# Rescheduling of the side work in the attention phase: deferred vector-engine subtractions and shifted slots for queries, normalised blocks, logits and gate stages

A Trainium2 kernel in raw Bass, reviewed for correctness before it was run.

## The reference

~~~python
import numpy as np
import jax
import jax.numpy as jnp
def _softmax(x, axis=-1):
    return jax.nn.softmax(x, axis=axis)
def _gelu(x):
    return jax.nn.gelu(x, approximate=True)
def _silu(x):
    return jax.nn.silu(x)
def _sigmoid(x):
    return jax.nn.sigmoid(x)
def _layernorm(x, axis=-1, eps=1e-05):
    m = jnp.mean(x, axis=axis, keepdims=True)
    v = jnp.var(x, axis=axis, keepdims=True)
    return (x - m) / jnp.sqrt(v + eps)
def _scatter_add(tgt, idx, src, axis=0):
    return tgt.at[idx].add(src)
def _segment_sum(src, seg, n):
    return jax.ops.segment_sum(src, seg, n)
kernel_name = 'mk_macaron_d1_jaxref_r8_69a994'
def setup_inputs(seed: int=0):
    np.random.seed(seed)
    _w = jnp.asarray
    def _L0_attn_setup():
        import jax, jax.numpy as jnp
        import numpy as np
        EMBED_DIM = 128
        LAMBDA_INIT = 0.8
        EPS = 1e-05
        key = jax.random.key(seed)
        ks = jax.random.split(key, 8)
        D = EMBED_DIM
        x = jax.random.normal(ks[0], (4, 256, D), dtype=jnp.float32)
        s = 1.0 / np.sqrt(D)
        w_q12 = jax.random.uniform(ks[1], (D, 2 * D), jnp.float32, -s, s)
        w_k12 = jax.random.uniform(ks[2], (D, 2 * D), jnp.float32, -s, s)
        w_v = jax.random.uniform(ks[3], (D, D), jnp.float32, -s, s)
        lambda_q1 = 0.1 * jax.random.normal(ks[4], (D,), jnp.float32)
        lambda_k1 = 0.1 * jax.random.normal(ks[5], (D,), jnp.float32)
        lambda_q2 = 0.1 * jax.random.normal(ks[6], (D,), jnp.float32)
        lambda_k2 = 0.1 * jax.random.normal(ks[7], (D,), jnp.float32)
        return {'x': x, 'w_q12': w_q12, 'w_k12': w_k12, 'w_v': w_v, 'lambda_q1': lambda_q1, 'lambda_k1': lambda_k1, 'lambda_q2': lambda_q2, 'lambda_k2': lambda_k2}
    _L0_attn_in = _L0_attn_setup()
    def _L0_ffn_setup():
        import jax, jax.numpy as jnp
        import numpy as np
        DIM = 128
        INTER = 128
        E = 8
        TOPK = 2
        ROUTE_SCALE = 1.0
        SHARED_INTER = 256
        B, S = (4, 256)
        def _moe_forward(x, gate_w, gate_b, w1, b1, w3, b3, w2, b2, ws1, bs1, ws3, bs3, ws2, bs2):
            Bq, Sq, D = x.shape
            xt = x.reshape(-1, D)
            logits = (xt @ gate_w.T + gate_b).astype(jnp.float32)
            scores = jax.nn.softmax(logits, axis=-1)
            top_w, top_i = jax.lax.top_k(scores, TOPK)
            weights = (top_w * ROUTE_SCALE).astype(x.dtype)
            gate_dense = jnp.sum(jax.nn.one_hot(top_i, E, dtype=x.dtype) * weights[..., None], axis=1)
            def expert(w1e, b1e, w3e, b3e, w2e, b2e):
                h = jax.nn.silu(xt @ w1e.T + b1e) * (xt @ w3e.T + b3e)
                return h @ w2e.T + b2e
            outs = jax.vmap(expert)(w1, b1, w3, b3, w2, b2)
            y = jnp.einsum('etd,te->td', outs, gate_dense)
            z = jax.nn.silu(xt @ ws1.T + bs1) * (xt @ ws3.T + bs3) @ ws2.T + bs2
            return (y + z).reshape(Bq, Sq, D)
        key = jax.random.key(seed)
        ks = jax.random.split(key, 10)
        def w(k, shape, scale=0.02):
            return jax.random.normal(k, shape, jnp.float32) * scale
        return {'x': jax.random.normal(ks[0], (B, S, DIM), jnp.float32), 'gate_w': w(ks[1], (E, DIM)), 'gate_b': jnp.zeros((E,), jnp.float32), 'w1': w(ks[2], (E, INTER, DIM)), 'b1': jnp.zeros((E, INTER), jnp.float32), 'w3': w(ks[3], (E, INTER, DIM)), 'b3': jnp.zeros((E, INTER), jnp.float32), 'w2': w(ks[4], (E, DIM, INTER)), 'b2': jnp.zeros((E, DIM), jnp.float32), 'ws1': w(ks[5], (SHARED_INTER, DIM)), 'bs1': jnp.zeros((SHARED_INTER,), jnp.float32), 'ws3': w(ks[6], (SHARED_INTER, DIM)), 'bs3': jnp.zeros((SHARED_INTER,), jnp.float32), 'ws2': w(ks[7], (DIM, SHARED_INTER)), 'bs2': jnp.zeros((DIM,), jnp.float32)}
    _L0_ffn_in = _L0_ffn_setup()
    _d = {'L0_attn_x': _L0_attn_in['x'], 'L0_attn_w_q12': _L0_attn_in['w_q12'], 'L0_attn_w_k12': _L0_attn_in['w_k12'], 'L0_attn_w_v': _L0_attn_in['w_v'], 'L0_attn_lambda_q1': _L0_attn_in['lambda_q1'], 'L0_attn_lambda_k1': _L0_attn_in['lambda_k1'], 'L0_attn_lambda_q2': _L0_attn_in['lambda_q2'], 'L0_attn_lambda_k2': _L0_attn_in['lambda_k2'], 'L0_ffn_gate_w': _L0_ffn_in['gate_w'], 'L0_ffn_gate_b': _L0_ffn_in['gate_b'], 'L0_ffn_w1': _L0_ffn_in['w1'], 'L0_ffn_b1': _L0_ffn_in['b1'], 'L0_ffn_w3': _L0_ffn_in['w3'], 'L0_ffn_b3': _L0_ffn_in['b3'], 'L0_ffn_w2': _L0_ffn_in['w2'], 'L0_ffn_b2': _L0_ffn_in['b2'], 'L0_ffn_ws1': _L0_ffn_in['ws1'], 'L0_ffn_bs1': _L0_ffn_in['bs1'], 'L0_ffn_ws3': _L0_ffn_in['ws3'], 'L0_ffn_bs3': _L0_ffn_in['bs3'], 'L0_ffn_ws2': _L0_ffn_in['ws2'], 'L0_ffn_bs2': _L0_ffn_in['bs2']}
    _x0 = _d['L0_attn_x']
    _d['L0_attn_x'] = jax.random.normal(jax.random.fold_in(jax.random.key(seed), 1), (1, 2048, 128), dtype=_x0.dtype)
    del _x0
    return _d
def reference(L0_attn_x, L0_attn_w_q12, L0_attn_w_k12, L0_attn_w_v, L0_attn_lambda_q1, L0_attn_lambda_k1, L0_attn_lambda_q2, L0_attn_lambda_k2, L0_ffn_gate_w, L0_ffn_gate_b, L0_ffn_w1, L0_ffn_b1, L0_ffn_w3, L0_ffn_b3, L0_ffn_w2, L0_ffn_b2, L0_ffn_ws1, L0_ffn_bs1, L0_ffn_ws3, L0_ffn_bs3, L0_ffn_ws2, L0_ffn_bs2):
    def _L0_attn_ref(x, w_q12, w_k12, w_v, lambda_q1, lambda_k1, lambda_q2, lambda_k2):
        import jax, jax.numpy as jnp
        import numpy as np
        EMBED_DIM = 128
        LAMBDA_INIT = 0.8
        EPS = 1e-05
        D = x.shape[-1]
        scale = D ** (-0.25)
        q12 = jnp.einsum('bsd,de->bse', x, w_q12)
        k12 = jnp.einsum('bsd,de->bse', x, w_k12)
        q1, q2 = jnp.split(q12, 2, axis=-1)
        k1, k2 = jnp.split(k12, 2, axis=-1)
        v = jnp.einsum('bsd,de->bse', x, w_v)
        attn1 = jnp.einsum('bqd,bkd->bqk', q1, k1) * scale
        attn2 = jnp.einsum('bqd,bkd->bqk', q2, k2) * scale
        lam1 = jnp.exp(jnp.sum(lambda_q1 * lambda_k1))
        lam2 = jnp.exp(jnp.sum(lambda_q2 * lambda_k2))
        lam_full = lam1 - lam2 + LAMBDA_INIT
        diff = jax.nn.softmax(attn1, axis=-1) - lam_full * jax.nn.softmax(attn2, axis=-1)
        out = jnp.einsum('bqk,bkd->bqd', diff, v)
        rms = jnp.sqrt(jnp.mean(out * out, axis=-1, keepdims=True) + EPS)
        return out / rms * (1.0 - LAMBDA_INIT)
    def _L0_ffn_ref(x, gate_w, gate_b, w1, b1, w3, b3, w2, b2, ws1, bs1, ws3, bs3, ws2, bs2):
        import jax, jax.numpy as jnp
        import numpy as np
        DIM = 128
        INTER = 128
        E = 8
        TOPK = 2
        ROUTE_SCALE = 1.0
        SHARED_INTER = 256
        B, S = (4, 256)
        def _moe_forward(x, gate_w, gate_b, w1, b1, w3, b3, w2, b2, ws1, bs1, ws3, bs3, ws2, bs2):
            Bq, Sq, D = x.shape
            xt = x.reshape(-1, D)
            logits = (xt @ gate_w.T + gate_b).astype(jnp.float32)
            scores = jax.nn.softmax(logits, axis=-1)
            top_w, top_i = jax.lax.top_k(scores, TOPK)
            weights = (top_w * ROUTE_SCALE).astype(x.dtype)
            gate_dense = jnp.sum(jax.nn.one_hot(top_i, E, dtype=x.dtype) * weights[..., None], axis=1)
            def expert(w1e, b1e, w3e, b3e, w2e, b2e):
                h = jax.nn.silu(xt @ w1e.T + b1e) * (xt @ w3e.T + b3e)
                return h @ w2e.T + b2e
            outs = jax.vmap(expert)(w1, b1, w3, b3, w2, b2)
            y = jnp.einsum('etd,te->td', outs, gate_dense)
            z = jax.nn.silu(xt @ ws1.T + bs1) * (xt @ ws3.T + bs3) @ ws2.T + bs2
            return (y + z).reshape(Bq, Sq, D)
        return _moe_forward(x, gate_w, gate_b, w1, b1, w3, b3, w2, b2, ws1, bs1, ws3, bs3, ws2, bs2)
    x = L0_attn_x
    x = x + 0.5 * _L0_ffn_ref(_layernorm(x, axis=-1), L0_ffn_gate_w, L0_ffn_gate_b, L0_ffn_w1, L0_ffn_b1, L0_ffn_w3, L0_ffn_b3, L0_ffn_w2, L0_ffn_b2, L0_ffn_ws1, L0_ffn_bs1, L0_ffn_ws3, L0_ffn_bs3, L0_ffn_ws2, L0_ffn_bs2)
    x = x + _L0_attn_ref(_layernorm(x, axis=-1), L0_attn_w_q12, L0_attn_w_k12, L0_attn_w_v, L0_attn_lambda_q1, L0_attn_lambda_k1, L0_attn_lambda_q2, L0_attn_lambda_k2)
    x = x + 0.5 * _L0_ffn_ref(_layernorm(x, axis=-1), L0_ffn_gate_w, L0_ffn_gate_b, L0_ffn_w1, L0_ffn_b1, L0_ffn_w3, L0_ffn_b3, L0_ffn_w2, L0_ffn_b2, L0_ffn_ws1, L0_ffn_bs1, L0_ffn_ws3, L0_ffn_bs3, L0_ffn_ws2, L0_ffn_bs2)
    return x
_drawn_inputs = setup_inputs
def setup_inputs(seed=0):
    import zlib
    import numpy as np
    out = dict(_drawn_inputs(seed))
    spreads = {'L0_ffn_gate_b': (0.0, 0.577),
     'L0_ffn_b1': (0.0, 0.8),
     'L0_ffn_b3': (0.0, 0.8),
     'L0_ffn_b2': (0.0, 0.363),
     'L0_ffn_bs1': (0.0, 0.8),
     'L0_ffn_bs3': (0.0, 0.8),
     'L0_ffn_bs2': (0.0, 0.1)}
    factors = {'L0_attn_lambda_q1': 8.0,
     'L0_attn_lambda_q2': 6.757,
     'L0_attn_lambda_k2': 3.026,
     'L0_ffn_gate_w': 3.004,
     'L0_ffn_w1': 8.0,
     'L0_ffn_w3': 8.0,
     'L0_ffn_w2': 8.0,
     'L0_ffn_ws1': 6.398,
     'L0_ffn_ws3': 6.324,
     'L0_ffn_ws2': 5.778}
    for name, (base, spread) in spreads.items():
        noise = np.random.default_rng([zlib.crc32(name.encode()), seed]).standard_normal(out[name].shape)
        drawn = base * np.exp(spread * noise) if base else spread * noise
        out[name] = jnp.asarray(drawn.astype(out[name].dtype))
    for name, factor in factors.items():
        out[name] = (out[name] * factor).astype(out[name].dtype)
    return out
~~~

## The kernel before

This version passed the check below.

Parts that the change does not touch are left out, as marked.

~~~python
from contextlib import ExitStack
import concourse.bass as bass
from concourse import mybir
from concourse.alu_op_type import AluOpType as ALU
F32 = mybir.dt.float32
F32R = mybir.dt.float32r
ACT = mybir.ActivationFunctionType
AX_X = mybir.AxisListType.X
P = 128
TOP = 2
def macaron(nc, x_in, w_units, cols_in, gate_b, b2_rows, attn_w, lambdas, out):
    T, D = x_in.shape
    E = gate_b.shape[1]
    NT = T // P
    BT = 4
    BLK = BT * P
    NB = NT // BT
    NU = w_units.shape[1] // (3 * P)
    NSH = NU - E
    GT_ = 2
    GRP = GT_ * P
    NG = NT // GT_
    CH = BLK
    NCH = T // CH
    HALF = T // 2
    assert D == P and T == NB * BLK and NCH == 4 and NB * 2 == NG
    SCALE = float(D) ** -0.25
    EPS = 1e-5
    LAMBDA_INIT = 0.8
    LAG = 3
    HR = 4
    WR = 3
    WCH = 2
    NWC = NU // WCH
    ONE, LOW = 2 * E, 32
    GR = LOW + E + 1
    BHI, BLO = 2 * E + 1, E + 1
    with ExitStack() as ctx:
        def sb(name, shape, dt=F32):
            return ctx.enter_context(nc.sbuf_tensor(name, shape, dt))
        def sem(name):
            return ctx.enter_context(nc.semaphore(name))
        WORD = 4
        ARENA = (5 * 2 * BT * GRP + (2 * HR + WR + 1) * BLK + 3 * T) * WORD
# ... lines 45 to 69 left out
        CONSTS = {"exponent": -0.5, "1/D": 1.0 / D, "EPS": EPS}
# ... lines 71 to 92 left out
        r1 = sb("r1", [P, NT])
        neg_c = sb("neg_c", [P, 2])
        def at(name, shape, word, dt=F32):
            size = 1
            for k in shape[1:]:
                size *= k
            assert (word + size) * WORD <= ARENA
            return nc.alloc_sbuf_tensor_at(name, shape, dt, offset=ARENA0 + word * WORD), word + size
        dt_parts, w = at("dt_parts", [P, 5, 2, BT, GRP], 0, F32R)
        h_ring, w = at("h_ring", [P, HR, 2, BLK], w, F32R)
        gated_ring, w = at("gated_ring", [P, WR, BLK], w)
        out_s, w = at("out_s", [P, BLK], w)
        p_rows, _ = at("p_rows", [P, 3, T], w)
        silu_ring, w = at("silu_ring", [P, 2, BLK], w)
        prod_ring, w = at("prod_ring", [P, 2, BLK], w)
# ... lines 108 to 117 left out
        h_low = lambda u: h_ring[:, u % HR, 1, :]
        silu_s = lambda u: silu_ring[:, u % 2, :]
        prod_s = lambda u: prod_ring[:, u % 2, :]
        gated = lambda u: gated_ring[:, u % WR, :]
        slots = [ctx.enter_context(nc.psum_tensor(f"slot{i}", [P, 2 * BLK], F32)) for i in range(2)]
        bank = {i: ctx.enter_context(nc.psum_tensor(f"bank{i}", [P, BLK], F32)) for i in range(4, 8)}
        single = bank[7]
        ps_h1 = lambda u: slots[0][:, (u % 2) * BLK:(u % 2 + 1) * BLK]
        ps_h3 = lambda u: slots[1][:, (u % 2) * BLK:(u % 2 + 1) * BLK]
        out_bank = lambda b: 4 + b % 2
        gate_bank = lambda ph, b: 5 if (ph, b) == (2, 0) else 7
        FFN_TURN, SIDE_TURN = 6, 5
        dt_bank = lambda c: 4 + 2 * (c % 2)
        score_chunk = lambda c: slots[c // 2][:, (c % 2) * CH:(c % 2 + 1) * CH]
        EXPS = 3
        dt_chunk = lambda g, c: NCH if c == NCH - 1 and g % 2 else c
        x_in_s = [sem(f"x_in{b}") for b in range(NB)]
        w_in_s = [sem(f"w_in{c}") for c in range(NWC)]
        aw_in_s, cols_in_s, gb_in_s, b2_in_s, lam_in_s = (sem(n) for n in ("aw_in", "cols_in", "gb_in", "b2_in", "lam_in_s"))
        out_stored = sem("out_stored")
        pool_const = sem("pool_const")
        w_high_done, w_low_done = sem("w_high_done"), sem("w_low_done")
        gw_high_done, gw_low_done = sem("gw_high_done"), sem("gw_low_done")
        aw_high_done, aw_low_done = sem("aw_high_done"), sem("aw_low_done")
        b2_high_done, b2_low_done = sem("b2_high_done"), sem("b2_low_done")
        turn_full, logits_read = sem("turn_full"), sem("logits_read")
        ve_ready, rstd_ready, xn_ready = sem("ve_ready"), sem("rstd_ready"), sem("xn_ready")
        xt_high_done, xt_low_done = sem("xt_high_done"), sem("xt_low_done")
        z_ready, ez_done, gate_rows_ready, gates_t_done = (sem(n) for n in ("z_ready", "ez_done", "gate_rows_ready", "gates_t_done"))
        h1_full, h3_full, gb_full = sem("h1_full"), sem("h3_full"), sem("gb_full")
        silu_done, prod_done, gated_done = sem("silu_done"), sem("prod_done"), sem("gated_done")
# ... lines 149 to 154 left out
        lam_ready, lam_exp = sem("lam_ready"), sem("lam_exp")
        scores_full, exp_done, neg_m_ready = (sem(n) for n in ("scores_full", "exp_done", "neg_m_ready"))
        neg_c_ready, scaled_done, diff0_ready, diff1_ready = (sem(n) for n in ("neg_c_ready", "scaled_done", "diff0_ready", "diff1_ready"))
        dt_high_done, dt_low_done = sem("dt_high_done"), sem("dt_low_done")
        o_full, o_s_done, o_tok_done, ssq_done = (sem(n) for n in ("o_full", "o_s_done", "o_tok_done", "ssq_done"))
# ... lines 160 to 164 left out
        XT = (0, 1, 0)
# ... lines 166 to 168 left out
        BATCHES = [(0, 0, BT), (0, BT, BT), (0, 2 * BT, 2 * BT), (2, 0, 2 * BT), (2, 2 * BT, 2 * BT)]
        STAGES = 20
        logits_no = lambda ph, b: (ph // 2) * NB + b
        def released(kind, *at):
            if kind == "xt":
                return xt_low_done, norm_no(*at) + 1
            if kind == "logits":
                return logits_read, logits_no(*at) + 1
            if kind == "gates":
                return gates_t_done, (at[0] // 2) * NB + at[1] + 1
            if kind == "out":
                return ffn_added, (at[0] // 2) * NB + at[1] + 1
            if kind == "dt":
                return dt_low_done, NCH * at[0] + at[1] + 1
            done = {"a": a_low_done, "v": v_low_done, "q": q_low_done, "o": o_tok_done}[kind]
            return done, (at[0] if at else 0) + 1
        def turned_behind(t, f):
            d = t - 2 + f
            return d, ((2 * (1 - f), 2 * (1 - f) + 1) if 0 <= d < NT else ())
        def attention_side(t, f):
            if (t, f) == (0, 0):
                yield "v", NB - 1
            if t % 2 == 1 and f == 0 and (t + 1) // 2 < NG:
                yield "q", (t + 1) // 2
            g, r = divmod(2 * t + f - 10, 4)
            for kind, at in (("o", 0), ("add_a", 1), ("add_b", 2)):
                gg = g if r == at else -1
                if 0 <= gg < NG:
                    yield kind, gg
            b, r = divmod(2 * t + f - 16, 8)
            for kind, at in (("norm_a", 0), ("norm_b", 1), ("xt", 2), ("logits", 3)):
                if r == at and 0 <= b < NB:
                    yield kind, 2, b
            first = 2 * t + f - 27
            if first == 0:
                yield "stages", 3, 0, 2
                yield "exp", 3
            if 1 <= first <= 3:
                yield "stages", 3, 6 * first - 4, 6 * first + 2
            if first == 4:
                yield "gates", 2, 0
                yield "gates", 2, 1
        def side(ph, s):
            if ph == 0:
                for k, lo, hi, at in ((0, 2, 10, 0), (0, 10, STAGES, 1), (1, 2, 7, 6), (1, 7, 12, 7),
                                      (1, 12, 17, 8), (1, 17, STAGES, 9), (2, 2, 5, 11), (2, 5, 8, 12),
                                      (2, 8, 11, 13), (2, 11, 14, 14), (2, 14, 17, 15), (2, 17, STAGES, 16)):
                    if s == at:
                        yield "stages", k, lo, hi
                if s in (1, 3, 5):
                    yield "weights", (s + 3) // 2
                if s == 4:
                    yield "lambda_sums",
                if s == 12:
                    yield "attention_weights",
                if s == 20:
                    yield "a",
                for kind, at in (("norm_a", 0), ("norm_b", 1), ("xt", 2), ("logits", 3)):
                    bb, rr = divmod(s - at, 2)
                    if rr == 0 and 1 <= bb < NB:
                        yield kind, 0, bb
                for k, at in ((1, 5), (2, 10)):
                    if s == at:
                        yield "stages", k, 0, 2
                        yield "exp", k
                for b, at in enumerate((1, 9, 17, 18)):
                    if s == at:
                        yield "gates", 0, b
            if ph == 2:
                if s <= 11:
                    t, f = divmod(2 * NT + s, 2)
                    yield "attention", t, f
                if s == 12:
                    yield "stages", 4, 0, 2
                    yield "exp", 4
                if 13 <= s <= 18:
                    yield "stages", 4, 3 * (s - 13) + 2, 3 * (s - 13) + 5
                if s in (19, 20):
                    yield "gates", 2, s - 17
            for kind, at in (("out", 0), ("norm_a", 1), ("norm_b", 2), ("xt", 3)):
                b, r = divmod(s - NU - LAG - at, NU)
                if r == 0 and 0 <= b < NB and (at == 0 or ph == 0):
                    yield (kind, ph, b) if at == 0 else (kind, 1, b)
            if ph == 0:
                if s in (40, 41, 44):
                    yield "v", (40, 41, 44).index(s)
                if s == 42:
                    yield "q", 0
        FFN_STEPS = {0: NB * NU + LAG + 3, 2: NB * NU + LAG + 1}
        block = ctx.enter_context(nc.Block())
        @block.tensor
        def _(pe):
            last_use = {}
            def bank_free(i):
                if i in last_use:
                    pe.wait_ge(*released(*last_use[i]))
            def use(i, *name):
                bank_free(i)
                use_at[name] = len(use_at), i
                last_use[i] = name
                return bank[i]
            def three(o_ap, stationary, moving, start=True, stop=True):
                (sh, sl), (mh, ml) = stationary, moving
                nc.tensor.matmul(o_ap, sh, mh, start=start, stop=False)
                nc.tensor.matmul(o_ap, sl, mh, start=False, stop=False)
                return nc.tensor.matmul(o_ap, sh, ml, start=False, stop=stop)
            def turn(ps, src, n):
                for j in range(n):
# ... lines 277 to 281 left out
            def xt_parts(ph, a, n):
                return xt_high[XT[ph]][:, a:a + n], xt_low[XT[ph]][:, a:a + n]
            def side_work(i, kind, *at):
                if kind == "xt":
                    ps = use(i, "xt", *at)
                    pe.wait_ge(xn_ready, norm_no(*at) + 1)
# ... lines 288 to 335 left out
            def ffn(ph):
                for s in range(FFN_STEPS[ph]):
                    b, e = divmod(s, NU)
                    n = unit_no(ph, s)
                    if s < NB * NU:
# ... lines 341 to 345 left out
                        if ph == 2 and s < 2:
                            pe.wait_ge(exp_done, EXPS * 2 * NT - 2 + s)
                        elif n >= 2:
                            pe.wait_ge(silu_done, n - 1)
                        three(ps_h1(n), (w_high[:, e, 0, :], w_low[:, e, 0, :]), xt_block).then_inc(h1_full, 1)
                        if ph == 2 and s < 2:
                            pe.wait_ge(exp_done, EXPS * 2 * NT)
                        elif n >= 2:
                            pe.wait_ge(prod_done, n - 1)
                        three(ps_h3(n), (w_high[:, e, 1, :], w_low[:, e, 1, :]), xt_block).then_inc(h3_full, 1)
                        if e >= NSH:
# ... lines 357 to 363 left out
                            if (ph, b, e) == (2, 1, NSH):
                                pe.wait_ge(o_s_done, NG)
                            if g:
                                pe.wait_ge(gated_done, g)
# ... lines 368 to 393 left out
            def scores(t, h):
                g = (t // GT_) % 2
                a = h * GRP + (t % GT_) * P
                if h == 0 and t % GT_ == 0:
                    pe.wait_ge(q_high_done, t // GT_ + 1)
                    pe.wait_ge(q_low_done, t // GT_ + 1)
                for c in range(NCH):
                    if c < EXPS and 2 * t + h >= 1:
                        pe.wait_ge(exp_done, EXPS * (2 * t + h - 1) + c + 1)
                    if (t, h, c) == (0, 0, 2):
                        side_work(FFN_TURN, "xt", 1, NB - 1)
                    if (t, h, c) == (0, 0, 3):
                        wait_xt(1, NB - 1)
                    three(score_chunk(c), (q_high[:, g, a:a + P], q_low[:, g, a:a + P]),
                          xt_parts(1, c * CH, CH)).then_inc(scores_full, 1)
            def times_v(g, c):
                if c == 0:
# ... lines 411 to 416 left out
                pe.wait_ge(dt_low_done, NCH * (GT_ * g + 1) + c + 1)
                for j in range(BT):
                    k = BT * c + j
                    last = three(single[:, 0:GRP], (v_high[:, k, :], v_low[:, k, :]),
                                 (dt_parts[:, dt_chunk(g, c), 0, j, :], dt_parts[:, dt_chunk(g, c), 1, j, :]),
                                 start=(k == 0), stop=(k == NT - 1))
                if c == NCH - 1:
                    last.then_inc(o_full, 1)
            def attention_half(i, t, f):
                g, c = divmod(2 * t + f - 6, NCH)
                if 0 <= g < NG:
                    times_v(g, c)
                d, chunks = turned_behind(t, f)
                for c in chunks:
                    ps = use(dt_bank(c), "dt", d, c)
                    if c == 0:
                        pe.wait_ge(diff0_ready, d + 1)
                    else:
                        pe.wait_ge(diff1_ready, 2 * d + (1 if c == 1 else 2))
                    turn(ps, lambda j: p_rows[:, d % 2, (BT * c + j) * P:(BT * c + j + 1) * P], BT)
                for work in attention_side(t, f):
                    if work[0] == "o":
                        pe.wait_ge(o_s_done, work[1] + 1)
                    side_work(i, *work)
            pe.wait_ge(pool_const, 2)
            side_work(FFN_TURN, "xt", 0, 0)
            pe.wait_ge(gw_low_done, 1)
            side_work(FFN_TURN, "logits", 0, 0)
            ffn(0)
            for t in range(NT):
                for f in range(2):
                    scores(t, f)
                    attention_half(SIDE_TURN, t, f)
            ffn(2)
        def turned(eng, *name):
            k, i = use_at[name]
            eng.wait_ge(turn_full, k + 1)
            return bank[i]
        @block.scalar
        def _(act):
            def copy(o_ap, i_ap, scale=1.0):
                return nc.scalar.activation(o_ap, i_ap, ACT.Copy, scale=scale)
            def weights(c):
                act.wait_ge(w_in_s[c], 16)
                copy(w_high[:, c * WCH:(c + 1) * WCH, :, :], w_raw[:, c * WCH:(c + 1) * WCH, :, :]).then_inc(w_high_done, 1)
            def side_work(kind, *at):
                if kind == "weights":
                    weights(*at)
                if kind == "attention_weights":
                    act.wait_ge(aw_in_s, 16)
                    copy(aw_high[:], aw_raw[:]).then_inc(aw_high_done, 1)
                if kind == "xt":
                    ph, b = at
                    ps = turned(act, "xt", ph, b)
                    copy(xt_high[XT[ph]][:, b * BLK:(b + 1) * BLK], ps[:]).then_inc(xt_high_done, 1)
                if kind == "exp":
                    k, = at
# ... lines 474 to 479 left out
                if kind == "gates":
                    ph, b = at
                    ps = turned(act, "gates", ph, b)
                    if (ph, b) == (0, 0):
                        act.wait_ge(cleared, 2)
                    copy(gates_t[0:GR, b * BLK:(b + 1) * BLK], ps[0:GR, :]).then_inc(gates_t_done, 1)
                if kind == "a":
                    ps = turned(act, "a")
                    copy(a_high[:].rearrange("p h c -> p (h c)"), ps[:, 0:2 * P]).then_inc(a_high_done, 1)
                if kind == "out":
                    ph, b = at
                    ob = (ph // 2) * NB + b
                    act.wait_ge(out_full, ob + 1)
                    if ob:
                        act.wait_ge(ffn_added, ob)
                    copy(out_s[:], bank[out_bank(b)][:], scale=0.5).then_inc(out_s_done, 1)
                if kind == "v":
                    b, = at
                    ps = turned(act, "v", b)
                    copy(v_high[:, b * BT:(b + 1) * BT, :], ps[:].rearrange("p (t d) -> p t d", t=BT)).then_inc(v_high_done, 1)
                if kind == "q":
                    g, = at
                    ps = turned(act, "q", g)
                    copy(q_high[:, g % 2, :], ps[:]).then_inc(q_high_done, 1)
                if kind == "o":
                    g, = at
                    ps = turned(act, "o", g)
                    if g:
                        act.wait_ge(attn_added, g)
                    copy(o_tok[:].rearrange("p t d -> p (t d)"), ps[:, 0:GRP]).then_inc(o_tok_done, 1)
                    act.wait_ge(o_tok_done, g + 1)
                    for j in range(GT_):
# ... lines 512 to 517 left out
            def ffn(ph):
                for s in range(FFN_STEPS[ph]):
                    n = unit_no(ph, s)
                    if s < NB * NU:
# ... lines 522 to 524 left out
                        if (ph, s) == (2, 0):
                            act.wait_ge(turn_full, use_at["dt", NT - 2, 1][0] + 1)
                        nc.scalar.activation(silu_s(n), ps_h1(n), ACT.Silu, bias=b1(s % NU)).then_inc(silu_done, 1)
                    r = s - 1
                    if 0 <= r < NB * NU:
                        rn = unit_no(ph, r)
                        if r % NU < NSH:
                            act.wait_ge(prod_done, rn + 1)
                        else:
                            act.wait_ge(gated_done, gated_no(ph, r) + 1)
                        if rn >= HR:
                            act.wait_ge(second_done, rn - HR + 1)
                        copy(h_high(rn), gated(rn)).then_inc(h_high_done, 1)
                    for work in side(ph, s):
                        side_work(*work)
            def dt_copy(t, c):
                ps = turned(act, "dt", t, c)
                q = slice((t % GT_) * P, (t % GT_ + 1) * P)
                copy(dt_parts[:, dt_chunk(t // GT_, c), 0, :, q], ps[:].rearrange("p (k q) -> p k q", k=BT)).then_inc(dt_high_done, 1)
            def exp(t, h, k):
                if t >= NT:
                    return
                if k == 0:
                    act.wait_ge(neg_m_ready, 2 * t + h + 1)
                if h == 0 and t >= 2 and k != 1:
                    act.wait_ge(turn_full, use_at["dt", t - 2, k + 1][0] + 1)
                if h == 1 and t >= 1:
                    if k == 0:
                        act.wait_ge(diff0_ready, t)
                    else:
                        act.wait_ge(diff1_ready, 2 * t - 2 + k)
                keys = slice(k * CH, T if k == 2 else (k + 1) * CH)
                nc.scalar.activation(p_rows[:, 2 if h else t % 2, keys], slots[1][:] if k == 2 else score_chunk(k),
                                     ACT.Exp, bias=neg_m[:, t % 2, h:h + 1], scale=SCALE,
                                     accum_out=sums[:, t % 2, h, k:k + 1]).then_inc(exp_done, 1)
            def attention_half(t, f):
                if f == 0 and 1 <= t <= NT:
                    act.wait_ge(neg_c_ready, t)
                    act.wait_ge(exp_done, EXPS * 2 * t)
                    copy(p_rows[:, 2, CH:T], p_rows[:, 2, CH:T], scale=neg_c[:, (t - 1) % 2:(t - 1) % 2 + 1]).then_inc(scaled_done, 1)
                d, chunks = turned_behind(t, f)
                exp(t, f, 0)
                exp(t, f, 1)
                for c in chunks[:1]:
                    dt_copy(d, c)
                exp(t, f, 2)
                for c in chunks[1:]:
                    dt_copy(d, c)
                g, c = divmod(2 * t + f - 6, NCH)
                if 0 <= g < NG and c == NCH - 1:
                    act.wait_ge(o_full, g + 1)
                    if g:
                        act.wait_ge(ssq_done, GT_ * g)
                    copy(o_s[:], single[:, 0:GRP]).then_inc(o_s_done, 1)
                for work in attention_side(t, f):
                    side_work(*work)
            act.wait_ge(cols_in_s, 16)
            copy(gw_high[:], cols[:, 2 * NU:2 * NU + E]).then_inc(gw_high_done, 1)
            weights(0)
            weights(1)
            act.wait_ge(b2_in_s, 32)
            act.wait_ge(pool_const, 5)
            copy(b2_st[0:BHI, :], b2_raw[0:BHI, :]).then_inc(b2_high_done, 1)
            copy(b2_high[LOW:LOW + BLO, :], b2_raw[LOW:LOW + BLO, :]).then_inc(b2_high_done, 1)
            side_work("xt", 0, 0)
            side_work("exp", 0)
            ffn(0)
            side_work("xt", 1, NB - 1)
            for t in range(NT):
                for f in range(2):
                    attention_half(t, f)
            ffn(2)
        @block.gpsimd
        def _(pool):
# ... lines 599 to 607 left out
            pool.wait_ge(cleared, 1)
            for i, first in enumerate((0, E)):
                if i:
                    pool.wait_ge(pool_const, 6)
# ... lines 612 to 618 left out
            def minus_half(v, y, t, factor, o_ap):
# ... lines 620 to 624 left out
                then(mul(t, t, const["-0.5", factor][:, 0:n]))
                then(nc.gpsimd.tensor_tensor(t, t, const["1.5", factor][:, 0:n], ALU.add))
                return mul(o_ap, y, t)
            def low(dst, src, high):
                return nc.gpsimd.tensor_tensor(dst, src, raw(high), ALU.subtract)
            def weights(c):
                pool.wait_ge(w_high_done, c + 1)
                u = slice(c * WCH, (c + 1) * WCH)
                low(w_low[:, u, :, :], w_raw[:, u, :, :], w_high[:, u, :, :]).then_inc(w_low_done, 1)
            def side_work(kind, *at):
                if kind == "norm_a":
                    k = norm_no(*at)
                    pool.wait_ge(ve_ready, k + 1)
# ... lines 638 to 640 left out
                if kind == "add_a":
                    g, = at
                    r = r1[:, g * GT_:(g + 1) * GT_]
                    pool.wait_ge(ssq_done, GT_ * (g + 1))
                    pool.wait_ge(neg_c_ready, GT_ * (g + 1))
                    if g:
                        pool.wait_ge(attn_added, g)
                    then(nc.gpsimd.tensor_tensor(f1[:], r, r, ALU.mult))
                    then(nc.gpsimd.tensor_tensor(f1[:], f1[:], ssq[:], ALU.mult))
                    then(nc.gpsimd.tensor_tensor(f1[:], f1[:], const["1/D"][:, 0:GT_], ALU.mult))
                    then(nc.gpsimd.tensor_tensor(f1[:], f1[:], const["EPS"][:, 0:GT_], ALU.add))
                    then(minus_half(f1[:], f2[:], ft[:], 1.0 - LAMBDA_INIT, f3[:]))
                    nc.gpsimd.tensor_tensor(f3[:], f3[:], r, ALU.mult).then_inc(factor_ready, 1)
                if kind == "weights":
                    weights(*at)
                if kind == "attention_weights":
                    pool.wait_ge(aw_high_done, 1)
                    low(aw_low[:], aw_raw[:], aw_high[:]).then_inc(aw_low_done, 1)
                if kind == "attention":
                    attention_half(*at)
            def attention_half(t, f):
                if f == 0 and 1 <= t <= NT:
                    pool.wait_ge(scaled_done, t)
                    for keys in (slice(CH, 2 * CH), slice(2 * CH, T)):
                        p1 = p_rows[:, (t - 1) % 2, keys]
                        nc.gpsimd.tensor_tensor(p1, p1, p_rows[:, 2, keys], ALU.add).then_inc(diff1_ready, 1)
                for work in attention_side(t, f):
                    side_work(*work)
            def ffn(ph):
                for s in range(FFN_STEPS[ph]):
                    r = s - 1
                    if 0 <= r < NB * NU:
                        rn = unit_no(ph, r)
                        pool.wait_ge(h_high_done, rn + 1)
                        low(h_low(rn), gated(rn), h_high(rn)).then_inc(h_low_done, 1)
                    for work in side(ph, s):
                        side_work(*work)
            pool.wait_ge(pool_const, 3)
            side_work("norm_a", 0, 0)
            pool.wait_ge(gw_high_done, 1)
            low(gw_low[:], cols[:, 2 * NU:2 * NU + E], gw_high[:]).then_inc(gw_low_done, 1)
            weights(0)
            weights(1)
            ffn(0)
            for t in range(NT):
                for f in range(2):
                    attention_half(t, f)
            ffn(2)
        @block.vector
        def _(dve):
# ... lines 691 to 698 left out
            def low(dst, src, high):
                return nc.vector.tensor_tensor(dst, src, raw(high), ALU.subtract)
            def best(part, src, top, marks, sel):
                n = src.shape[1]
# ... lines 703 to 713 left out
            def gate_stage(k, i):
# ... lines 715 to 746 left out
                if i == 19:
# ... lines 748 to 750 left out
                    nc.vector.tensor_tensor(rows[:, :, E:2 * E], a, raw(hi), ALU.subtract).then_inc(gate_rows_ready, 1)
            def side_work(kind, *at):
                if kind == "norm_a":
                    ph, b = at
# ... lines 755 to 767 left out
                    after("norm")
                    nc.vector.tensor_scalar(ve[:], mv[:, :, 1], EPS, None, ALU.add).then_inc(ve_ready, 1)
                if kind == "norm_b":
                    ph, b = at
# ... lines 772 to 785 left out
                if kind == "logits":
# ... lines 787 to 790 left out
                    nc.vector.tensor_tensor(g1[:, b * BT:(b + 1) * BT, :], ps[:, 0:BT * E].rearrange("p (t e) -> p t e", e=E),
                                            gb[:].unsqueeze(1).to_broadcast([P, BT, E]), ALU.add).then_inc(logits_read, 1)
                if kind == "stages":
                    k, lo, hi = at
# ... lines 795 to 798 left out
                if kind == "lambda_sums":
                    dve.wait_ge(lam_in_s, 16)
                    did("lambda", nc.vector.tensor_tensor(lam_prod[:], lam_in[:, 0:4:2, :], lam_in[:, 1:4:2, :], ALU.mult))
                    after("lambda")
                    nc.vector.tensor_reduce(lam_s[:], lam_prod[:], AX_X, ALU.add).then_inc(lam_ready, 1)
                if kind == "a":
                    dve.wait_ge(lam_exp, 1)
# ... lines 806 to 812 left out
                if kind == "out":
                    ph, b = at
                    ps = turned(dve, "out", ph, b)
                    flat = xb(b).rearrange("p t d -> p (t d)")
                    nc.vector.tensor_tensor(flat, ps[:], flat, ALU.add).then_inc(ffn_added, 1)
                if kind == "v":
                    b, = at
# ... lines 820 to 838 left out
            def ffn(ph):
                for s in range(FFN_STEPS[ph]):
                    n = unit_no(ph, s)
                    if s < NB * NU:
# ... lines 843 to 848 left out
                        nc.vector.scalar_tensor_tensor(gated(n) if e < NSH else prod_s(n), ps_h3(n), b3(e), silu_s(n),
                                                       ALU.add, ALU.mult).then_inc(prod_done, 1)
                        if e >= NSH:
                            dve.wait_ge(prod_done, n + 1)
                            dve.wait_ge(gb_full, g + 1)
                            if n >= WR:
                                dve.wait_ge(h_low_done, n - WR + 1)
                            nc.vector.tensor_tensor(gated(n), bank[gate_bank(ph, b)][:], prod_s(n), ALU.mult).then_inc(gated_done, 1)
                    for work in side(ph, s):
                        side_work(*work)
            def dt_low_part(t, c):
                q = slice((t % GT_) * P, (t % GT_ + 1) * P)
                k = dt_chunk(t // GT_, c)
                ps = turned(dve, "dt", t, c)
# ... lines 863 to 865 left out
            def half_max(t, h, half):
                if half == 0 and 2 * t + h:
                    dve.wait_ge(neg_m_ready, 2 * t + h)
                dve.wait_ge(scores_full, NCH * (2 * t + h) + 2 * half + 2)
                did("max", nc.vector.tensor_reduce(maxes[:, half:half + 1], slots[half][:], AX_X, ALU.max))
            def row_max(t, h):
                after("max")
                nc.vector.tensor_scalar(neg_m[:, t % 2, h:h + 1], maxes[:, 0:1], maxes[:, 1:2], -SCALE,
                                        ALU.max, ALU.mult).then_inc(neg_m_ready, 1)
            def ratio(t):
                i = t % 2
                dve.wait_ge(exp_done, EXPS * 2 * (t + 1))
                did("combine", nc.vector.tensor_reduce(total[:], sums[:, i, :, :], AX_X, ALU.add))
                after("combine")
                did("combine", nc.vector.reciprocal(r2[:], total[:, 1:2]))
                nc.vector.reciprocal(r1[:, t:t + 1], total[:, 0:1])
                if t == 0:
                    after("lambda")
                after("combine")
                nc.vector.tensor_scalar(neg_c[:, i:i + 1], total[:, 0:1], r2[:], neg_lam[:], ALU.mult, ALU.mult).then_inc(neg_c_ready, 1)
            def combine(t):
                dve.wait_ge(neg_c_ready, t + 1)
                nc.vector.scalar_tensor_tensor(p_rows[:, t % 2, 0:CH], p_rows[:, 2, 0:CH], neg_c[:, t % 2:t % 2 + 1],
                                               p_rows[:, t % 2, 0:CH], ALU.mult, ALU.add).then_inc(diff0_ready, 1)
            def attention_half(t, f):
                new = f == 0 and 1 <= t <= NT
                if t < NT:
                    half_max(t, f, 0)
                if new:
                    ratio(t - 1)
                if t < NT:
                    half_max(t, f, 1)
                    row_max(t, f)
                if new:
                    combine(t - 1)
                d, chunks = turned_behind(t, f)
                for c in chunks:
                    dt_low_part(d, c)
                for work in attention_side(t, f):
                    side_work(*work)
            nc.vector.memset(raw(pick[:]), 0.0).then_inc(cleared, 1)
            nc.vector.memset(raw(gates_t[:]), 0.0).then_inc(cleared, 1)
            for e in range(E):
                last = nc.vector.memset(rank[:, e:e + 1], float(E - e))
            did("gate", last)
            side_work("norm_a", 0, 0)
            side_work("norm_b", 0, 0)
            side_work("xt", 0, 0)
            dve.wait_ge(b2_high_done, 2)
            low(b2_st[LOW:LOW + BLO, :], b2_raw[LOW:LOW + BLO, :], b2_high[LOW:LOW + BLO, :]).then_inc(b2_low_done, 1)
            side_work("logits", 0, 0)
            side_work("stages", 0, 0, 2)
            ffn(0)
            side_work("xt", 1, NB - 1)
            for t in range(NT):
                for f in range(2):
                    attention_half(t, f)
            ffn(2)
        @block.sync
        def _(sp):
            x_rows = x_in.rearrange("(t p) d -> p t d", p=P)
            out_rows = out.rearrange("(t p) d -> p t d", p=P)
            w_rows = w_units.rearrange("p (u k c) -> p u k c", k=3, c=P)
            load_x = lambda b: sp.dma_start(xb(b), x_rows[:, b * BT:(b + 1) * BT, :]).then_inc(x_in_s[b], 16)
            def load_weights(c):
                sp.dma_start(w_raw[:, c * WCH:(c + 1) * WCH, :, :], w_rows[:, c * WCH:(c + 1) * WCH, :, :]).then_inc(w_in_s[c], 16)
            load_x(0)
            sp.dma_start(cols[:], cols_in).then_inc(cols_in_s, 16)
            load_weights(0)
            sp.dma_start(gb[:], gate_b[0, :].partition_broadcast(P)).then_inc(gb_in_s, 16)
            load_weights(1)
            sp.dma_start(b2_raw[0:BHI, :], b2_rows[0:BHI, :]).then_inc(b2_in_s, 16)
            sp.dma_start(b2_raw[LOW:LOW + BLO, :], b2_rows[BHI:BHI + BLO, :]).then_inc(b2_in_s, 16)
# ... lines 939 to 948 left out
def kernel(L0_attn_x, L0_attn_w_q12, L0_attn_w_k12, L0_attn_w_v, L0_attn_lambda_q1, L0_attn_lambda_k1,
# ... lines 950 to 954 left out
    B, T, D = L0_attn_x.shape
    S = L0_ffn_ws1.shape[0] // P
    as_np = lambda a: np.asarray(a)
    first = np.concatenate([as_np(L0_ffn_ws1).reshape(S, P, D), as_np(L0_ffn_w1)]).transpose(2, 0, 1)
    third = np.concatenate([as_np(L0_ffn_ws3).reshape(S, P, D), as_np(L0_ffn_w3)]).transpose(2, 0, 1)
    second = np.concatenate([as_np(L0_ffn_ws2).reshape(D, S, P).transpose(1, 0, 2), as_np(L0_ffn_w2)]).transpose(2, 0, 1)
    w_units = np.stack([first, third, second], axis=2).reshape(P, -1)
    b1 = np.concatenate([as_np(L0_ffn_bs1).reshape(S, P), as_np(L0_ffn_b1)]).T
    b3 = np.concatenate([as_np(L0_ffn_bs3).reshape(S, P), as_np(L0_ffn_b3)]).T
# ... lines 964 to 973 left out
    args = [nc.dram_tensor(k, a.shape, mybir.dt.from_np(a.dtype), kind="ExternalInput").ap() for k, a in ins.items()]
    result = nc.dram_tensor("result", (T, D), F32, kind="ExternalOutput").ap()
# ... lines 976 to 979 left out
~~~

## The change

The change lets the vector engine publish each row maximum earlier. PSUM evacuations that used to close a half-step (the second turned chunk, and the q, xt and logits work) now run in the next half-step, behind its first `half_max`. Side work is spread over the half-steps so that the tensor engine's side bank has at most one deferred user per half-step. The stages of gate batch 3 and the end of the attention tail inside the second FFN move two half-steps later to match; batch 4's stages and gates move one step. `OWN`, `SCALE_AT` and `diff_done` parameterise the split of the difference between engines, at its old setting.

~~~diff
--- before.py
+++ after.py
@@ -129,8 +129,14 @@
         FFN_TURN, SIDE_TURN = 6, 5
         dt_bank = lambda c: 4 + 2 * (c % 2)
         score_chunk = lambda c: slots[c // 2][:, (c % 2) * CH:(c % 2 + 1) * CH]
         EXPS = 3
+        OWN, SCALE_AT = 1, 0
+        LATE = ("q", "xt", "logits", "o", "gates")
+        def diff_done(t, c):
+            if c < OWN:
+                return diff0_ready, t + 1
+            return diff1_ready, (t + 1) * (3 - OWN) - (1 if c < 2 else 0)
         dt_chunk = lambda g, c: NCH if c == NCH - 1 and g % 2 else c
         x_in_s = [sem(f"x_in{b}") for b in range(NB)]
         w_in_s = [sem(f"w_in{c}") for c in range(NWC)]
         aw_in_s, cols_in_s, gb_in_s, b2_in_s, lam_in_s = (sem(n) for n in ("aw_in", "cols_in", "gb_in", "b2_in", "lam_in_s"))
@@ -187,20 +193,21 @@
             return d, ((2 * (1 - f), 2 * (1 - f) + 1) if 0 <= d < NT else ())
         def attention_side(t, f):
             if (t, f) == (0, 0):
                 yield "v", NB - 1
-            if t % 2 == 1 and f == 0 and (t + 1) // 2 < NG:
-                yield "q", (t + 1) // 2
-            g, r = divmod(2 * t + f - 10, 4)
+            n = 2 * t + f
+            if n % 4 == 0 and n // 4 + 1 < NG:
+                yield "q", n // 4 + 1
+            g, r = divmod(n - 10, 4)
             for kind, at in (("o", 0), ("add_a", 1), ("add_b", 2)):
                 gg = g if r == at else -1
                 if 0 <= gg < NG:
                     yield kind, gg
-            b, r = divmod(2 * t + f - 16, 8)
-            for kind, at in (("norm_a", 0), ("norm_b", 1), ("xt", 2), ("logits", 3)):
+            b, r = divmod(n - 16, 8)
+            for kind, at in (("norm_a", 0), ("norm_b", 1), ("xt", 3), ("logits", 5)):
                 if r == at and 0 <= b < NB:
                     yield kind, 2, b
-            first = 2 * t + f - 27
+            first = n - 29
             if first == 0:
                 yield "stages", 3, 0, 2
                 yield "exp", 3
             if 1 <= first <= 3:
@@ -234,18 +241,18 @@
                 for b, at in enumerate((1, 9, 17, 18)):
                     if s == at:
                         yield "gates", 0, b
             if ph == 2:
-                if s <= 11:
+                if s <= 13:
                     t, f = divmod(2 * NT + s, 2)
                     yield "attention", t, f
-                if s == 12:
+                if s == 13:
                     yield "stages", 4, 0, 2
                     yield "exp", 4
-                if 13 <= s <= 18:
-                    yield "stages", 4, 3 * (s - 13) + 2, 3 * (s - 13) + 5
-                if s in (19, 20):
-                    yield "gates", 2, s - 17
+                if 14 <= s <= 19:
+                    yield "stages", 4, 3 * (s - 14) + 2, 3 * (s - 14) + 5
+                if s in (20, 21):
+                    yield "gates", 2, s - 18
             for kind, at in (("out", 0), ("norm_a", 1), ("norm_b", 2), ("xt", 3)):
                 b, r = divmod(s - NU - LAG - at, NU)
                 if r == 0 and 0 <= b < NB and (at == 0 or ph == 0):
                     yield (kind, ph, b) if at == 0 else (kind, 1, b)
@@ -428,12 +435,9 @@
                     times_v(g, c)
                 d, chunks = turned_behind(t, f)
                 for c in chunks:
                     ps = use(dt_bank(c), "dt", d, c)
-                    if c == 0:
-                        pe.wait_ge(diff0_ready, d + 1)
-                    else:
-                        pe.wait_ge(diff1_ready, 2 * d + (1 if c == 1 else 2))
+                    pe.wait_ge(*diff_done(d, c))
                     turn(ps, lambda j: p_rows[:, d % 2, (BT * c + j) * P:(BT * c + j + 1) * P], BT)
                 for work in attention_side(t, f):
                     if work[0] == "o":
                         pe.wait_ge(o_s_done, work[1] + 1)
@@ -549,26 +553,31 @@
                 if h == 0 and t >= 2 and k != 1:
                     act.wait_ge(turn_full, use_at["dt", t - 2, k + 1][0] + 1)
                 if h == 1 and t >= 1:
                     if k == 0:
-                        act.wait_ge(diff0_ready, t)
+                        act.wait_ge(*diff_done(t - 1, 0))
                     else:
-                        act.wait_ge(diff1_ready, 2 * t - 2 + k)
+                        act.wait_ge(*diff_done(t - 1, k))
                 keys = slice(k * CH, T if k == 2 else (k + 1) * CH)
                 nc.scalar.activation(p_rows[:, 2 if h else t % 2, keys], slots[1][:] if k == 2 else score_chunk(k),
                                      ACT.Exp, bias=neg_m[:, t % 2, h:h + 1], scale=SCALE,
                                      accum_out=sums[:, t % 2, h, k:k + 1]).then_inc(exp_done, 1)
             def attention_half(t, f):
-                if f == 0 and 1 <= t <= NT:
-                    act.wait_ge(neg_c_ready, t)
-                    act.wait_ge(exp_done, EXPS * 2 * t)
-                    copy(p_rows[:, 2, CH:T], p_rows[:, 2, CH:T], scale=neg_c[:, (t - 1) % 2:(t - 1) % 2 + 1]).then_inc(scaled_done, 1)
+                def scale_p2():
+                    if f == 0 and 1 <= t <= NT:
+                        keys = slice(OWN * CH, T)
+                        act.wait_ge(neg_c_ready, t)
+                        act.wait_ge(exp_done, EXPS * 2 * t)
+                        copy(p_rows[:, 2, keys], p_rows[:, 2, keys], scale=neg_c[:, (t - 1) % 2:(t - 1) % 2 + 1]).then_inc(scaled_done, 1)
                 d, chunks = turned_behind(t, f)
+                if SCALE_AT == 0: scale_p2()
                 exp(t, f, 0)
                 exp(t, f, 1)
+                if SCALE_AT == 1: scale_p2()
                 for c in chunks[:1]:
                     dt_copy(d, c)
                 exp(t, f, 2)
+                if SCALE_AT == 2: scale_p2()
                 for c in chunks[1:]:
                     dt_copy(d, c)
                 g, c = divmod(2 * t + f - 6, NCH)
                 if 0 <= g < NG and c == NCH - 1:
@@ -660,9 +669,9 @@
                     attention_half(*at)
             def attention_half(t, f):
                 if f == 0 and 1 <= t <= NT:
                     pool.wait_ge(scaled_done, t)
-                    for keys in (slice(CH, 2 * CH), slice(2 * CH, T)):
+                    for keys in ((slice(CH, 2 * CH),) if OWN == 1 else ()) + (slice(2 * CH, T),):
                         p1 = p_rows[:, (t - 1) % 2, keys]
                         nc.gpsimd.tensor_tensor(p1, p1, p_rows[:, 2, keys], ALU.add).then_inc(diff1_ready, 1)
                 for work in attention_side(t, f):
                     side_work(*work)
@@ -884,26 +893,40 @@
                 after("combine")
                 nc.vector.tensor_scalar(neg_c[:, i:i + 1], total[:, 0:1], r2[:], neg_lam[:], ALU.mult, ALU.mult).then_inc(neg_c_ready, 1)
             def combine(t):
                 dve.wait_ge(neg_c_ready, t + 1)
-                nc.vector.scalar_tensor_tensor(p_rows[:, t % 2, 0:CH], p_rows[:, 2, 0:CH], neg_c[:, t % 2:t % 2 + 1],
-                                               p_rows[:, t % 2, 0:CH], ALU.mult, ALU.add).then_inc(diff0_ready, 1)
+                nc.vector.scalar_tensor_tensor(p_rows[:, t % 2, 0:OWN * CH], p_rows[:, 2, 0:OWN * CH], neg_c[:, t % 2:t % 2 + 1],
+                                               p_rows[:, t % 2, 0:OWN * CH], ALU.mult, ALU.add).then_inc(diff0_ready, 1)
             def attention_half(t, f):
                 new = f == 0 and 1 <= t <= NT
                 if t < NT:
                     half_max(t, f, 0)
+                    late_part(t, f)
                 if new:
                     ratio(t - 1)
                 if t < NT:
                     half_max(t, f, 1)
                     row_max(t, f)
                 if new:
                     combine(t - 1)
+                for work in attention_side(t, f):
+                    if work[0] not in LATE:
+                        side_work(*work)
                 d, chunks = turned_behind(t, f)
-                for c in chunks:
+                for c in chunks[:1]:
+                    dt_low_part(d, c)
+                if t >= NT:
+                    late_part(*divmod(2 * t + f + 1, 2))
+            def late_part(t, f):
+                t, f = divmod(2 * t + f - 1, 2)
+                if t < 0:
+                    return
+                d, chunks = turned_behind(t, f)
+                for c in chunks[1:]:
                     dt_low_part(d, c)
                 for work in attention_side(t, f):
-                    side_work(*work)
+                    if work[0] in LATE:
+                        side_work(*work)
             nc.vector.memset(raw(pick[:]), 0.0).then_inc(cleared, 1)
             nc.vector.memset(raw(gates_t[:]), 0.0).then_inc(cleared, 1)
             for e in range(E):
                 last = nc.vector.memset(rank[:, e:e + 1], float(E - e))
@@ -919,8 +942,9 @@
             side_work("xt", 1, NB - 1)
             for t in range(NT):
                 for f in range(2):
                     attention_half(t, f)
+            late_part(NT, 0)
             ffn(2)
         @block.sync
         def _(sp):
             x_rows = x_in.rearrange("(t p) d -> p t d", p=P)
~~~

## The check

The check is the build for the chip, then a run in the instruction-level simulator with its race detector on. The run must end, and the outputs must be finite and agree with the reference within bounds. The ways it can end:

A. it passes
B. a data race: two accesses to the same memory (SBUF, PSUM or DRAM) that nothing orders, a PSUM bank conflict among them
C. a semaphore race: a wait that different increments can meet, or an increment or clear that is not ordered with a wait and can change what the wait sees
D. deadlock or hang: instructions wait on each other for ever, whether the build finds the cycle, the simulator stops, or the run times out
E. NaN or inf turns up in an output or on the way
F. wrong values: finite, but they differ from the reference by more than the check allows
G. a read of memory that was never written or still holds another tile's data, or an access out of bounds
H. the build refuses the kernel: no space, an operand or instruction that the hardware rules do not allow, or a check of the builder such as low-precision accumulation
I. the chip stops the program with an error

## The review, before the run

Write n = 2t + f for the half-step.

**Difference counts: safe.** With `OWN = 1`, `diff_done` gives `diff0_ready >= d+1` for chunk 0. It gives `diff1_ready >= 2d+1` for chunk 1 and `2d+2` for chunks 2 and 3. These are the old numbers, and Pool still increments twice per t. `SCALE_AT = 0` keeps ACT's order.

**Turn banks 4 and 6: safe.**
- Row d turns chunks 0 and 1 at n = 2d+3, and chunks 2 and 3 at 2d+4.
- DVE now takes chunk 1 inside half-step 2d+4, after `half_max(t, f, 0)`.
- PE reuses bank 6 at 2d+4 only after `scores`, so that `half_max` can already be met.
- `dt_low_done` still rises in chunk order. `times_v(g, 1)` at 4g+7 and `times_v(g, 3)` at 4g+9 come late enough.

**Side bank 5: safe.**
- A DVE release deferred from n happens in n+1, behind scores that PE issues after its half-step n. Two users in one half-step would therefore lock if the first were deferred.
- The slots are q at n%4=0, o at 2, xt at 3 (19, 27) and logits at 1 (21, 29).
- Only n=0 has two users, and its first, `v`, is not in `LATE`.

**q ring: safe.** q(g) at n = 4g-4 overwrites the slot last read at 4g-5. Both ACT and DVE wait for a turn that PE issues after those scores.

**Tail: safe.**
- `late_part(NT, 0)` drains n=31. For t >= NT the late part runs in its own half-step.
- logits(2,3) at n=45 (s=13) therefore precedes `stages 4, 0, 2` in that step.
- Gates for blocks 2 and 3 at s=20 and 21 precede block 2's first expert at s=22.

**Gate batch 3: least trusted.** `BATCHES[3] = (2, 0, 2 * BT)` covers blocks 0 and 1 of phase 2, so its first stages need logits(2,1).
- That work falls at n = 16+8+5 = 29.
- `first = n - 29` puts `stages 3, 0, 2` at n=29 too. The generator yields logits first, which was enough when DVE ran the list in order.
- DVE now splits the list. `LATE` holds `"logits"` but not `"stages"`.
- At (14,1), the loop `if work[0] not in LATE` skips logits and runs the stages at once.
- logits(2,1) runs only in `late_part(15, 0)` at n=30, later in the same instruction stream.

The stages read `g1`, which logits writes with `.then_inc(logits_read, 1)`. The Trainium skill's VectorE page says a read after a write on that engine still needs a semaphore. The startup sequence issues logits(0,0) and then `stages 0, 0, 2`, so a `logits_read` wait must stand in the stage code that is not shown. Its natural value for this batch is `logits_no(2, 1) + 1` = 6. Phase 0 gives four increments and block (2,0) the fifth. The sixth sits behind the wait on the same engine.

The stall then spreads:
- DVE never reaches `dt_low_part(13, 0)`, which now follows the early side work.
- At n=30 PE calls `times_v(6, 0)` and waits for `dt_low_done >= 53`, which never comes.
- ACT waits in `exp 3` for the stages' result.
- Pool then starves as well.

If the stages had no exact wait, they would read what phase 0 left in `g1` for block 1. That would give wrong gates or a race report instead. The earlier half-steps showed no unordered access that would be reported first.

A small repair is to start batch 3 a half-step later, or to add `"stages"` to `LATE`.

Chances: A 4%, B 3%, C 1%, D 85%, E 0%, F 5%, G 1%, H 1%, I 0%.

Forecast: D

## The result

The version deadlocked.

~~~text
DeadlockException: Deadlock detected!
simulate(): machine quiescent with 34 timeline(s) still parked — deadlock:
  core 0 I-2186: parked on DeviceAcquire { device: Engine { engine: PE, component: WAIT_STAGE }, role: OTHER, parts: DeviceParts { mask: 65535, mode: 0 } }
  core 0 I-2186: parked on SemWait { wait: SyncWait { sync_type: semaphore, id: 164, ant_name: Some("dt_low_done"), wait_mode: sem_ge_imm, wait_value: Some(53), wait_reg: None }, receive_overhead_ns: 29 }
  core 0 I-2187: parked on DeviceAcquire { device: Engine { engine: PE, component: WAIT_STAGE }, role: OTHER, parts: DeviceParts { mask: 65535, mode: 0 } }
  core 0 I-2188: parked on DeviceAcquire { device: Engine { engine: PE, component: WAIT_STAGE }, role: OTHER, parts: DeviceParts { mask: 65535, mode: 0 } }
  core 0 I-2189: parked on DeviceAcquire { device: Engine { engine: PE, component: WAIT_STAGE }, role: OTHER, parts: DeviceParts { mask: 65535, mode: 0 } }
  core 0 I-2190: parked on DeviceAcquire { device: Engine { engine: PE, component: WAIT_STAGE }, role: OTHER, parts: DeviceParts { mask: 65535, mode: 0 } }
  core 0 I-2191: parked on DeviceAcquire { device: Engine { engine: PE, component: WAIT_STAGE }, role: OTHER, parts: DeviceParts { mask: 65535, mode: 0 } }
  core 0 I-2192: parked on DeviceAcquire { device: Engine { engine: PE, component: WAIT_STAGE }, role: OTHER, parts: DeviceParts { mask: 65535, mode: 0 } }
  core 0 I-2193: parked on DeviceAcquire { device: Engine { engine: PE, component: WAIT_STAGE }, role: OTHER, parts: DeviceParts { mask: 65535, mode: 0 } }
  core 0 I-3798: parked on SemWait { wait: SyncWait { sync_type: semaphore, id: 131, ant_name: Some("z_ready"), wait_mode: sem_ge_imm, wait_value: Some(4), wait_reg: None }, receive_overhead_ns: 8 }
  core 0 I-3800: parked on DeviceAcquire { device: Engine { engine: Activation, component: WAIT_STAGE }, role: OTHER, parts: DeviceParts { mask: 65535, mode: 0 } }
  core 0 I-4542: parked on SemWait { wait: SyncWait { sync_type: semaphore, id: 160, ant_name: Some("scaled_done"), wait_mode: sem_ge_imm, wait_value: Some(15), wait_reg: None }, receive_overhead_ns: 35 }
  core 0 I-4543: parked on DeviceAcquire { device: Engine { engine: Pool, component: W
~~~

## The repair

A later version passed the same check. Against the failing version:

~~~diff
--- before.py
+++ after.py
@@ -200,25 +200,25 @@
             g, r = divmod(n - 10, 4)
             for kind, at in (("o", 0), ("add_a", 1), ("add_b", 2)):
                 gg = g if r == at else -1
                 if 0 <= gg < NG:
                     yield kind, gg
             b, r = divmod(n - 16, 8)
             for kind, at in (("norm_a", 0), ("norm_b", 1), ("xt", 3), ("logits", 5)):
                 if r == at and 0 <= b < NB:
                     yield kind, 2, b
-            first = n - 29
+            first = n - 30
             if first == 0:
                 yield "stages", 3, 0, 2
                 yield "exp", 3
-            if 1 <= first <= 3:
-                yield "stages", 3, 6 * first - 4, 6 * first + 2
-            if first == 4:
+            if 1 <= first <= 2:
+                yield "stages", 3, 9 * first - 7, 9 * first + 2
+            if first == 3:
                 yield "gates", 2, 0
                 yield "gates", 2, 1
         def side(ph, s):
             if ph == 0:
                 for k, lo, hi, at in ((0, 2, 10, 0), (0, 10, STAGES, 1), (1, 2, 7, 6), (1, 7, 12, 7),
                                       (1, 12, 17, 8), (1, 17, STAGES, 9), (2, 2, 5, 11), (2, 5, 8, 12),
                                       (2, 8, 11, 13), (2, 11, 14, 14), (2, 14, 17, 15), (2, 17, STAGES, 16)):
                     if s == at:
                         yield "stages", k, lo, hi
~~~

## Which parts matter

Each of these was run through the same check:

- only the part of the repair at lines 209 to 209 (from `first = n - 29`) of the failing version: deadlocked, as before
- only the part of the repair at lines 213 to 215 (from `if 1 <= first <= 3:`) of the failing version: deadlocked, as before

## Why

Write n = 2t + f. The cause is that the vector engine now runs one half-step's side work in two portions, while one item of the second portion feeds one of the first.

`LATE = ("q", "xt", "logits", "o", "gates")` defers logits but not stages. In `attention_side`, logits(2, b) falls at n = 16 + 8b + 5, so logits(2, 1) is at n = 29. `first = n - 29` puts `yield "stages", 3, 0, 2` at the same n = 29. `BATCHES[3]` is `(2, 0, 2 * BT)`, so these stages need blocks 0 and 1 of phase 2, which includes logits(2, 1).

The vector engine's order at (14, 1) is:
1. The loop `if work[0] not in LATE` skips logits(2, 1) and starts `stages 3, 0, 2`.
2. `dt_low_part(13, 0)` follows.
3. logits(2, 1) runs only in `late_part(15, 0)`, called from the next half-step.

So the waiter stands before its own producer in one instruction stream. The stage code is left out. It must wait for logits(2, 1), most likely as `logits_read >= 6`. The printed tool text breaks off before any vector-engine line, so that wait is inferred.

The printed lines agree with this place.
- `dt_low_done` 53 is `NCH * (GT_ * g + 1) + c + 1` with g = 6, c = 0, the tensor engine in `times_v(6, 0)` at n = 30. Rows 0 to 12 give 52 increments. The 53rd is `dt_low_part(13, 0)`, behind the stuck stages.
- `z_ready` 4 fits the fourth batch's exponential (k = 3) on the scalar engine, listed at n = 29. Its code is left out too.
- `scaled_done` 15 is Pool at (15, 0). The scalar engine would raise it at the start of n = 30, but it comes after the exponential where that engine is stuck.

Both parts of the repair are needed, as the runs of parts show.

`first = n - 30` moves `stages 3, 0, 2` and its exponential to n = 30. There `late_part(15, 0)` comes earlier in `attention_half` than the early side work, so logits(2, 1) precedes the stages. The run of lines 213 to 215 alone keeps n = 29, hence the original inversion, and deadlocked.

Line 209 alone removes the inversion but also moves `first == 4` to n = 34. In the second FFN n = 32 + s, so the gates of blocks 0 and 1 would be turned at s = 2. With `NSH` = 2, that is the step of block 0's first routed expert. On the scalar, Pool and vector engines `side(ph, s)` follows the step's expert work. If the tensor engine does the same and waits there for the gates, it waits for a turn that it issues only later in the same step. That code is left out and no tool text is printed for this run, so the second cycle is inferred from the step numbers.

The new lines 213 to 215 run stages 2 to 20 in two portions, 2 to 11 at n = 31 and 11 to 20 at n = 32. The gates are then at `first == 3`, n = 33, which is s = 1 and one step ahead of the expert. On that reading the parts together restore both orders, so this is a cure and not a silencing of the check.

Neither part touches `OWN`, `SCALE_AT`, `diff_done` or the new slots for `"q"` and `"xt"`, all of which stayed in the version that passed.

## On a chip

Yes, it would hang there too: the Trainium skill's page Debugging Trainium Hangs lists an unsatisfiable set of semaphore waits as a cause of a kernel-level hang, and its PSUM page says the vector engine's queue is strict FIFO, so logits cannot overtake the stages. This rests on those pages, on the code order and on the inferred wait in the stage code; no chip run is shown.

## The review in hindsight

The review was right. The deciding step was to read `LATE` against the list that `attention_side` yields at n = 29: "DVE now splits the list. `LATE` holds `"logits"` but not `"stages"`." It also predicted the tensor engine's wait for `dt_low_done >= 53` in `times_v(6, 0)`, which the tool printed.

One of its two proposed repairs is not enough alone: "start batch 3 a half-step later". Line 209 alone does exactly that, and it still deadlocked. The review checked the gates' deadline for blocks 2 and 3 ("at s=20 and 21 precede block 2's first expert at s=22") but did not repeat that count for blocks 0 and 1 after its own shift. With `first == 4` at n = 34 the gates come at s = 2, the step of block 0's first expert. The other proposal, adding `"stages"` to `LATE`, was not run.

## What to carry to other kernels

When one engine's work list is split into an early and a deferred portion, look in every list for an item that consumes another item of the same list, and check that the split keeps the producer first on that engine. When work is then moved later to mend the order, count the deadline at the other end of the chain as well. Here a shift of one half-step alone still deadlocked, and the version that passed also compressed the stages behind it.
